# A change to a kernel

A Trainium2 kernel in raw Bass. Each change is traced through the code before it is run; then its result is given, and at the end why.

## The inputs

From the reference program:

~~~python
kernel_name = 'mk_gnn_ffn_d2_gnn_r32_17fb08'
~~~

The reference program's inputs, by name, type and shape:

~~~text
x: float32 [3125, 256]
src: int32 [50000]
dst: int32 [50000]
edge_type_64: int32 [50000]
L0_gnn_W: float32 [256, 256]
L0_gnn_a_src: float32 [8, 32]
L0_gnn_a_dst: float32 [8, 32]
L0_gnn_bias: float32 [256]
L0_ffn_Wr: float32 [256, 8]
L0_ffn_br: float32 [8]
L0_ffn_W1: float32 [8, 256, 512]
L0_ffn_b1: float32 [8, 512]
L0_ffn_W2: float32 [8, 512, 256]
L0_ffn_b2: float32 [8, 256]
L0_ffn_gamma: float32 [256]
L0_ffn_beta: float32 [256]
L1_gnn_query_emb: float32 [256]
L1_gnn_Wq: float32 [256, 256]
L1_gnn_bq: float32 [256]
L1_gnn_Wk: float32 [256, 256]
L1_gnn_bk: float32 [256]
L1_gnn_Wv: float32 [256, 256]
L1_gnn_bv: float32 [256]
L1_gnn_rel_w: float32 [64, 64]
L1_gnn_Wo: float32 [256, 256]
L1_gnn_bo: float32 [256]
L1_gnn_gamma: float32 [256]
L1_gnn_beta: float32 [256]
L1_ffn_router_w: float32 [32, 256]
L1_ffn_router_b: float32 [32]
L1_ffn_W1: float32 [32, 256, 64]
L1_ffn_b1: float32 [32, 64]
L1_ffn_W2: float32 [32, 64, 256]
L1_ffn_b2: float32 [32, 256]
~~~

## The kernel

This version passes the check below. Parts that the changes do not touch are left out, as marked.

~~~python
from contextlib import ExitStack
import numpy as np
import concourse.bass as bass
from concourse import mybir
F32 = mybir.dt.float32
BF16 = mybir.dt.bfloat16
I32 = mybir.dt.int32
U32 = mybir.dt.uint32
ALU = mybir.AluOpType
ACT = mybir.ActivationFunctionType
AX_X = mybir.AxisListType.X
P = 128
N = 3125
E = 50000
D = 256
DC = D // P
WIN = -(-N // P)
# ... lines 18 to 23 left out
BATCH = 16
STEPS = -(-(TILES + WIN - 1) // (2 * BATCH)) * 2 * BATCH
SC = 4
SP = STEPS // SC
NEG = -1e30
BANK = 512
UNR = 5
# ... lines 31 to 37 left out
H1, F1 = 4, 64
# ... lines 39 to 45 stand in the diff
    def enter(self, i, per, trips, first=0):
        self.entered, self.per, self.trips = self.count, per, trips
        self.at = None if isinstance(i, int) else self.count + (i * per if not first else i * per - first * per)
# ... lines 49 to 54 left out
    def inc(self, ins):
        ins.then_inc(self.sem, 1)
        self.count += 1
    def wait(self):
        self.eng.wait_ge(self.sem, self.value())
    def link(self, ins):
        self.inc(ins)
        self.wait()
# ... lines 63 to 66 left out
def wait(eng, sem, value):
    if not isinstance(value, int) or value > 0:
        eng.wait_ge(sem, value)
class Kernel:
    chain = None
    loads = 0
    def expect_loads(self, n):
        self.loads += n
        return 16 * self.loads
# ... lines 76 to 78 left out
def allocate(ctx, nc, k):
    def dram(name, shape, dt):
        return nc.dram_tensor(name, shape, dt).ap()
    def sb(name, shape, dt=F32):
        return ctx.enter_context(nc.sbuf_tensor(name, shape, dt))
    k.dve_steps = ctx.enter_context(nc.semaphore("dve_steps"))
    k.ln_var = ctx.enter_context(nc.semaphore("ln_var"))
# ... lines 86 to 97 stand in the diff
    k.x_rows = dram("x_rows", [NPAD, D], F32)
    slots = WIN + 31
    k.sorted_rows = dram("sorted_rows", [slots * P, COMB], F32)
    k.ident = sb("ident", [P, P])
    k.iota_row = sb("iota_row", [P, P])
    k.iota_col = sb("iota_col", [P, 1])
    k.ones = sb("ones", [P, P])
# ... lines 105 to 120 left out
    def __init__(self, ctx, nc, k, name, turn=0, turns=1):
# ... lines 122 to 126 left out
        self.before, self.turns = k.ln_rounds + turn + 1, turns
# ... lines 128 to 151 left out
        def sb(name, shape, dt=F32):
            return ctx.enter_context(nc.sbuf_tensor(name, shape, dt))
        def ps(name, shape):
            return ctx.enter_context(nc.psum_tensor(name, shape, F32))
        def sem(name):
            return ctx.enter_context(nc.semaphore(name))
        tiles = sb("tiles", [TP, TC, 3, P], I32)
        ends_i = sb("ends_i", [TP, 2, TC], I32)
        ends_w = sb("ends_w", [TP, 2, TC])
        count = sb("count", [TP, TC])
# ... lines 162 to 212 left out
        turned = sem("turned0")
        xt_ready = sem("xt0_ready")
# ... lines 215 to 401 left out
            def turn(w):
                act.wait_ge(turned, w + 1)
                wait(act, mm_done, w + 1 - UNR)
                act.copy(xt[:, w % UNR, :, :], ps_t[w % 2]).then_inc(xt_ready, 1)
            def take(w):
                act.wait_ge(mm_done, w + 1)
                wait(act, h_kept[w // UNR % 2], 32 * (w // XN))
                act.copy(h[:, w % XN, 0:R0], ps_h[w % 2][:, 0:R0])
                act.copy(ad[:, w, :], ps_h[w % 2][:, R0:RW]).then_inc(h_ready, 1)
# ... lines 411 to 450 left out
            def turn(w):
                pe.wait_ge(normed, w + 1)
                wait(pe, xt_ready, w - 1)
                for c in range(DC):
                    mm = pe.transpose(ps_t[w % 2][:, c, :], xn[:, w % XN, c * P:(c + 1) * P], k.ident[:, :])
                mm.then_inc(turned, 1)
# ... lines 457 to 534 left out
GROUP = 4
GROUPS = BATCH // GROUP
BATCHES = STEPS // BATCH
QP = 2
# ... lines 539 to 544 stand in the diff
    def ps(name, shape):
        return ctx.enter_context(nc.psum_tensor(n + name, shape, F32))
    def sem(name):
        return ctx.enter_context(nc.semaphore(n + name))
    R = 3
    two = range(2)
    ring = range(R)
    g = [sb(f"rows{b}", [P, BATCH, R0]) for b in ring]
# ... lines 553 to 559 stand in the diff
    bwd = sb("bwd", [PH, P])
    diff = sb("diff", [PH, P])
# ... lines 562 to 571 left out
    ini2 = sb("ini2", [PH, 2, BATCH])
# ... lines 573 to 581 stand in the diff
    ps_ctx = ps_t[0:PH, A + 2 * BATCH:A + 4 * BATCH]
    ps_fac = ps_t[:, A + 4 * BATCH:A + 4 * BATCH + H]
    look = ps("look", [P, BANK])[:, 0:3 * PH].rearrange("p (s j h) -> p s j h", j=3, h=H)
    steps_in = [sem(f"steps_in{b}") for b in ring]
    rows_in = [sem(f"rows_in{b}") for b in ring]
    masks_ready = sem("masks_ready")
# ... lines 588 to 606 left out
    LAST_BATCH = BATCHES - 1
    BY_ACT = (3,)
# ... lines 609 to 615 stand in the diff
    block = ctx.enter_context(nc.Block())
# ... lines 617 to 625 left out
    def _(sp):
# ... lines 627 to 629 left out
        def load_cut(m):
            steps = k.step_cut[m * BATCH:(m + 1) * BATCH, :]
            sp.dma_start(cut[m % R][:, :],
                         steps.unsqueeze(1).to_broadcast([BATCH, H, P + 4])).then_inc(steps_in[m % R], 16)
        def keep_one_hots(m):
            sp.wait_ge(masks_ready, m + 1)
            sp.dma_start(k.step_to[:, m * BATCH * P:(m + 1) * BATCH * P], to_dst[m % R][:, :]).then_inc(kept[m % 2], 16)
            for q in range(GROUPS):
# ... lines 638 to 648 stand in the diff
                load_cut(m + R)
# ... lines 650 to 655 stand in the diff
            if t >= R * BATCH and t % GROUP == 0:
                pool.wait_ge(summed, t - R * BATCH + GROUP)
# ... lines 658 to 668 left out
    def _(v):
# ... lines 670 to 738 left out
        def values(m, q, half, groups=1):
            if q == half == 0:
                v.wait_ge(prob_in_rows, m + 1)
            lo = q * GROUP + half * GROUP // 2
            steps = slice(lo, lo + GROUP // 2)
            vals = g[m % R][:, steps, 0:D].rearrange("p s (h f) -> p s h f", h=H)
            pr = ps_p.rearrange("p (s h) -> p s h", h=H)[:, steps, :]
            ins = v.tensor_tensor(vals, vals, pr.unsqueeze(3).to_broadcast([P, GROUP // 2, H, F]), ALU.mult)
            if half:
                ins.then_inc(hot_ready, groups)
        def add(m, steps, w):
            for s in steps:
# ... lines 751 to 754 left out
                v.tensor_tensor(acc[:, w[s], :], acc[:, w[s], :], psm[t % NB], ALU.add).then_inc(added, 1)
        def add_bias(r):
            at = slice(r * UNR, (r + 1) * UNR)
            v.wait_ge(bias_in, all_bias_in)
# ... lines 759 to 764 stand in the diff
# ... lines 765 to 821 left out
        values(LAST_BATCH, 0, 1, groups=2)
# ... lines 823 to 827 left out
    def _(act):
        def masks(m):
            if m >= BATCHES:
                return
            act.wait_ge(steps_in[m % R], 32 * (m // R + 1))
            wait_kept(act, m - R)
            act.activation(to_dst[m % R][:, :], rel[m % R][:, :], ACT.Abs, scale=-1.0, bias=k.iota_col[:, 0:1]
                           ).then_inc(distances, 1)
            act.wait_ge(distances, m + 1)
            act.activation(to_dst[m % R][:, :], to_dst[m % R][:, :], ACT.Relu, scale=-1.0, bias=k.ones[:, 0:1]
                           ).then_inc(masks_ready, 1)
        def values(m, steps):
            for s in steps:
                row = g[m % R][:, s, :]
                for h in range(H):
                    x = row[:, h * F:(h + 1) * F]
                    ins = act.activation(x, x, ACT.Copy, scale=row[:, D + h:D + h + 1])
            if steps[-1] == BATCH - 1:
                ins.then_inc(msg_ready, 1)
# ... lines 847 to 849 left out
        def probabilities(m):
            act.wait_ge(diff_ready, m + 1)
            act.activation(prob[0:PH, :], diff[:, :], ACT.Exp).then_inc(prob_ready, 1)
# ... lines 853 to 869 stand in the diff
    def _(pe):
        load_windows = windows(pe, "pe_w")
        def look_up(m, w, steps):
# ... lines 873 to 898 left out
        def sums(m, steps):
            for s in steps:
                t, q = m * BATCH + s, s // GROUP
                if s % GROUP == 0:
                    pe.wait_ge(hot_ready, m * GROUPS + q + 1)
# ... lines 904 to 907 left out
# ... lines 908 to 914 stand in the diff
        turn_probabilities(0)
        look_up(1, load_windows(1), range(BATCH))
# ... lines 917 to 933 stand in the diff
    H, F = H1, F1
    LOTS2 = STEPS // LONG
    PAIRS2 = LONG // QP
    CHUNK = 8
    CHUNKS = STEPS // CHUNK
    CHUNK_PAIRS = CHUNK // QP
# ... lines 940 to 942 left out
    def sb(name, shape, dt=F32):
        return ctx.enter_context(nc.sbuf_tensor(n + name, shape, dt))
    def ps(name, shape):
        return ctx.enter_context(nc.psum_tensor(n + name, shape, F32))
    def sem(name):
        return ctx.enter_context(nc.semaphore(n + name))
    two = range(2)
# ... lines 950 to 952 left out
    spare = k.x[:, :, :].rearrange("p w d -> p (w d)")[:, 0:SPARE * R1].rearrange("p (s r) -> p s r", r=R1)
# ... lines 954 to 959 left out
    def pair_at(t):
        pair = t // QP
        return pair % ROWS_SEMS, 16 * QP * (pair // ROWS_SEMS + 1)
    def pieces(m):
# ... lines 964 to 971 stand in the diff
# ... lines 972 to 983 left out
    node0 = [sb(f"node0_{b}", [H, P]) for b in two]
    ini2 = sb("ini2", [P, 2, LONG])
# ... lines 986 to 992 stand in the diff
# ... lines 993 to 1007 left out
    with_relation = {}
    contexts_made = {}
    ps_t = ps("turned", [P, BANK])
    A = 2 * P
# ... lines 1012 to 1025 stand in the diff
    transposed = sem("transposed")
# ... lines 1027 to 1034 left out
    summed = sem("summed")
# ... lines 1036 to 1042 stand in the diff
        sets = []
# ... lines 1044 to 1049 left out
    def message_by_tensor(eng, t):
        row = rows_at(t, 1)[:, 0, :]
        vals = row[:, D:2 * D].rearrange("p (h f) -> p h f", h=H)
        return eng.tensor_tensor(vals, vals, row[:, plo:plo + H].unsqueeze(2).to_broadcast([P, H, F]), ALU.mult)
    @block.sync
    def _(sp):
# ... lines 1056 to 1068 stand in the diff
                sp.dma_start(node0[m % 2][:, :], k.step_of[0, m * LONG, :].partition_broadcast(H)
                             ).then_inc(labels_in[b], 16)
        def load_hots(g):
            wait(sp, summed, (g - GROUPS + 1) * GROUP)
            sp.dma_start(of_dst[g % GROUPS][:, :, :], k.step_of[:, g * GROUP:(g + 1) * GROUP, :]
                         ).then_inc(hot_in[g % GROUPS], 16)
        def load_cut(m):
            b = m % 2
            steps = k.step_cut[m * LONG:(m + 1) * LONG, :]
# ... lines 1078 to 1142 left out
    @block.vector
# ... lines 1144 to 1160 stand in the diff
            v.wait_ge(looked, m * PAIRS2 + (q + 1))
            keys = rows_at(m * LONG + q * QP, QP)[:, :, 0:D]
            v.tensor_tensor(keys, keys, ps_q[q % 2][:, :, :], ALU.mult).then_inc(look_used, 1)
        def score_reduce(m, q):
            at = slice(q * QP, (q + 1) * QP)
            v.wait_ge(look_used, m * PAIRS2 + (q + 1))
            keys = rows_at(m * LONG + q * QP, QP)[:, :, 0:D]
# ... lines 1168 to 1228 left out
        def add(t, w):
# ... lines 1230 to 1232 left out
            if t % LONG == LONG - 2 and t + 2 < STEPS:
                c.inc(v.tensor_copy(fac[:, :], bank[t % NB][:, FAC:FAC + H]))
            wait(v, added, t)
            v.tensor_tensor(acc[:, w[t % 8], :], acc[:, w[t % 8], :], psm[t % NB], ALU.add).then_inc(added, 1)
# ... lines 1237 to 1252 stand in the diff
            for q in range(PAIRS2):
# ... lines 1254 to 1272 left out
                elif q == 2:
# ... lines 1274 to 1282 stand in the diff
                    w = load_windows(first, 8)
                if q == 2 and m:
                    made = newest_maximum(m)
                elif q == 3:
                    v.wait_ge(k.dve_steps, made)
# ... lines 1288 to 1304 left out
    def _(act):
        def message(t):
# ... lines 1307 to 1309 left out
            for h in range(H):
                x = row[:, D + h * F:D + (h + 1) * F]
                ins = act.activation(x, x, ACT.Copy, scale=row[:, plo + h:plo + h + 1])
            ins.then_inc(msg_ready["act"], 1)
# ... lines 1314 to 1316 left out
        def probabilities(m):
# ... lines 1318 to 1324 stand in the diff
                t = m * LONG + lo
                ins = act.copy(rows_at(t, hi - lo)[:, :, plo:plo + H], turned[:, lo:hi, :])
            ins.then_inc(prob_in_rows, 1)
        def take(t):
            if t not in pool_no:
                return
            j = pool_no[t]
            act.wait_ge(summed, t + 1)
            if j >= NS:
                act.wait_ge(added, by_pool[j - NS] + 1)
            act.copy(taken[j % NS][:, :], psm[t % NB]).then_inc(copied, 1)
        for m in range(LOTS2):
            probabilities(m)
            act.wait_ge(prob_in_rows, m + 1)
# ... lines 1339 to 1346 stand in the diff
    def _(pe):
# ... lines 1348 to 1366 stand in the diff
                for j in range(3):
# ... lines 1368 to 1427 left out
def mix_first(nc, k, a):
    with ExitStack() as ctx:
        def sb(name, shape, dt=F32):
            return ctx.enter_context(nc.sbuf_tensor(name, shape, dt))
        def sem(name):
            return ctx.enter_context(nc.semaphore(name))
        two = range(2)
# ... lines 1435 to 1439 left out
        TB = 4
        ps_t = [ctx.enter_context(nc.psum_tensor(f"ps1_t{i}", [P, BANK], F32)) for i in range(TB)]
        ps_n = [ctx.enter_context(nc.psum_tensor(f"ps1_n{c}", [P, BANK], F32))[:, 0:1] for c in range(DC)]
        ln = k.ln_rounds
# ... lines 1444 to 1451 stand in the diff
            sp.dma_start(k.wr[:, :, :], a["L0_ffn_Wr"].rearrange("(c p) e -> p c e", p=P)).then_inc(k.loads_in, 16)
            sp.dma_start(k.br[:, :], a["L0_ffn_br"].unsqueeze(0)).then_inc(k.loads_in, 16)
        @block.vector
        def _(v):
# ... lines 1456 to 1465 left out
            for r in range(WROUNDS):
# ... lines 1467 to 1488 left out
                for j in range(UNR):
                    ins = v.bn_aggr(k.mv1[:, r * UNR + j, :], stats[b][:, j, :])
                    if j < UNR - 1:
                        c.inc(ins)
                ins.then_inc(k.ln_var, 1)
# ... lines 1494 to 1500 stand in the diff
        def _(act):
            def apply(r, j):
                w = r * UNR + j
                act.activation(xn[r % 2][:, j, :], k.x[:, w, :], ACT.Identity, scale=k.rstd[:, w:w + 1],
# ... lines 1505 to 1519 stand in the diff
                        take(r, j - 2)
                take(r, UNR - 2)
                take(r, UNR - 1)
        @block.tensor
        def _(pe):
            for w in range(WIN):
                rows = LAST if w == WIN - 1 else P
                of = xn[w // UNR % 2][:, w % UNR, :]
                pe.wait_ge(normed, w + 1)
# ... lines 1529 to 1538 stand in the diff
CAPACITY = float(-(-N * 5 // (E0 * 4)))
def route_first(nc, k, a):
    with ExitStack() as ctx:
        def sb(name, shape, dt=F32):
            return ctx.enter_context(nc.sbuf_tensor(name, shape, dt))
        def sem(name):
            return ctx.enter_context(nc.semaphore(name))
# ... lines 1546 to 1551 left out
        ps = ctx.enter_context(nc.psum_tensor("ps_route", [P, BANK], F32))
# ... lines 1553 to 1621 left out
def feed_first(nc, k, a):
    with ExitStack() as ctx:
        def sb(name, shape, dt=F32):
            return ctx.enter_context(nc.sbuf_tensor(name, shape, dt))
        def sem(name):
            return ctx.enter_context(nc.semaphore(name))
# ... lines 1628 to 1659 left out
        def _(sp):
# ... lines 1661 to 1667 left out
            sp.dma_start(beta[:, :], a["L0_ffn_beta"].partition_broadcast(P)).then_inc(loaded, 16)
            for j, name in enumerate("kvq"):
                sp.dma_start(k.wqkv[:, :, j, :], a[f"L1_gnn_W{name}"].rearrange("(c p) f -> p c f", p=P)
                             ).then_inc(k.w_in, 16)
                sp.dma_start(k.bqkv[:, j, :], a[f"L1_gnn_b{name}"].partition_broadcast(P)).then_inc(k.w_in, 16)
# ... lines 1673 to 1680 stand in the diff
            sp.wait_ge(k.w_in, 16 * QKV_LOADS)
# ... lines 1682 to 1686 left out
        def _(pe):
            for i in range(WROUNDS):
                for t in range(UP):
                    ef, half = t // 2, t % 2
# ... lines 1691 to 1731 left out
        def _(v):
# ... lines 1733 to 1760 left out
            for i in range(WROUNDS):
# ... lines 1762 to 1797 left out
                if 0 < i <= NORMED:
                    v.wait_ge(k.ln_std, ln + own_std[i] + 1)
                    c.link(v.reciprocal(rstd3[:, :], std3[:, :]))
                    for j in range(UNR):
                        w = (i - 1) * UNR + j
                        c.inc(v.tensor_scalar(k.xn3[:, w, :], k.x[:, w, :], mv3[:, i - 1, j, 0:1], rstd3[:, j:j + 1],
                                              ALU.subtract, ALU.mult))
                    c.wait()
# ... lines 1806 to 1813 stand in the diff
# ... lines 1814 to 1827 left out
def project_second(nc, k, a):
    with ExitStack() as ctx:
        def sb(name, shape, dt=F32):
            return ctx.enter_context(nc.sbuf_tensor(name, shape, dt))
        def sem(name):
# ... lines 1833 to 1843 stand in the diff
# ... lines 1844 to 1850 left out
        rstd = sb("ln3_rstd", [P, LATE])
        ps_t = [bank(f"ps3_t{i}") for i in range(2)]
# ... lines 1853 to 1860 stand in the diff
        kv_kept = [sem(f"kv_kept{j}") for j in range(2)]
        loaded, all_loaded = k.loads_in, k.expect_loads(2)
# ... lines 1863 to 1918 left out
        def _(v):
            c = k.chain_on(v)
            def statistics():
# ... lines 1922 to 1924 left out
                for j in range(LATE):
                    ins = v.bn_aggr(mv[:, j, :], stats[:, j, :])
# ... lines 1927 to 1938 stand in the diff
                v.tensor_tensor(kv[:, i % KV, :].rearrange("p (a f) -> p a f", a=2),
                                ps_kv[i % 2][:, :].rearrange("p (a f) -> p a f", a=2), b[:, 0:2, :], ALU.add)
                if i >= QR:
                    v.wait_ge(part, part_no[i - QR, 2])
                v.scalar_tensor_tensor(out=q[:, i % QR, :], in0=ps_q[i % 2][:, 0:D], scalar=0.125,
                                       in1=b[:, 2, :], op0=ALU.mult, op1=ALU.add).then_inc(q_ready, 1)
            def subtract(i, t):
# ... lines 1946 to 1948 left out
            for s in range(WIN + 2):
# ... lines 1950 to 1957 left out
# ... lines 1958 to 1974 stand in the diff
                else:
                    act.wait_ge(q_ready, i + 1)
                act.copy(k.q3[:, i, t, :], q[:, i % QR, :]).then_inc(part, 1)
# ... lines 1978 to 1988 left out
        def _(pe):
# ... lines 1990 to 2001 stand in the diff
# ... lines 2002 to 2012 left out
SLOTS = WIN + E1 - 1
# ... lines 2014 to 2017 left out
def mix_second(nc, k, a):
    with ExitStack() as ctx:
        def sb(name, shape, dt=F32):
            return ctx.enter_context(nc.sbuf_tensor(name, shape, dt))
        def sem(name):
            return ctx.enter_context(nc.semaphore(name))
# ... lines 2024 to 2041 left out
        ps_m = [bank(f"ps4_m{i}") for i in range(2)]
# ... lines 2043 to 2047 left out
        xin_in = [sem(f"xin_in{b}") for b in range(2)]
# ... lines 2049 to 2056 stand in the diff
        normed = sem("normed5")
# ... lines 2058 to 2175 left out
# ... lines 2176 to 2185 stand in the diff
                act.activation(std[:, which, lo:hi], mv[:, which, lo:hi, 1], ACT.Sqrt, bias=k.eps[:, 0:1]
# ... lines 2187 to 2216 left out
        def _(pe):
# ... lines 2218 to 2221 left out
            def turn(bank, src):
                for c in range(DC):
# ... lines 2224 to 2230 stand in the diff
                                   start=(c == 0), stop=(c == DC - 1))
                mm.then_inc(mm_done, 1)
            def multiply_messages(r):
# ... lines 2234 to 2241 stand in the diff
            def logits(r, w):
# ... lines 2243 to 2265 left out
        def sb(name, shape, dt=F32):
            return ctx.enter_context(nc.sbuf_tensor("place_" + name, shape, dt))
        def sem(name):
            return ctx.enter_context(nc.semaphore(name))
        before = sb("before", [P, P])
# ... lines 2271 to 2274 left out
        count = sb("count", [P, E1, WIN])
# ... lines 2276 to 2278 left out
        tiles = sb("tiles_f", [P, E1])
# ... lines 2280 to 2367 left out
def feed_second(nc, k, a, out):
    with ExitStack() as ctx:
        def sb(name, shape, dt=F32):
            return ctx.enter_context(nc.sbuf_tensor(name, shape, dt))
        def sem(name):
            return ctx.enter_context(nc.semaphore(name))
# ... lines 2374 to 2386 left out
        ps_h = [bank(f"ps5_h{i}") for i in range(2)]
# ... lines 2388 to 2395 stand in the diff
        hid_t_ready = sem("hid5_t_ready")
# ... lines 2397 to 2453 left out
        def _(act):
            def take_hidden(t):
                act.wait_ge(hid_turned, t + 1)
# ... lines 2457 to 2466 stand in the diff
            take_hidden(SLOTS - 1)
        @block.tensor
        def _(pe):
            load = experts(pe, "pe_expert")
            pe.wait_ge(k.w_in, 16 * (QKV_LOADS + DC + 3))
# ... lines 2472 to 2487 stand in the diff
                                   start=(c == 0), stop=(c == DC - 1))
# ... lines 2489 to 2507 left out
def build(nc, a, out):
    k = Kernel()
    with ExitStack() as ctx:
        def sb(on, name, shape, dt=F32):
            return on.enter_context(nc.sbuf_tensor(name, shape, dt))
        allocate(ctx, nc, k)
# ... lines 2514 to 2525 stand in the diff
            k.by_dst = sb(stage, "ad0", [P, WIN, 3, H0], BF16)
# ... lines 2527 to 2534 left out
            feed_first(nc, k, a)
# ... lines 2536 to 2543 stand in the diff
            k.lg = sb(stage, "logits", [P, WIN, E1])
# ... lines 2545 to 2573 left out
~~~

## The check

Each version is built for the chip and then run in the instruction-level simulator with its race detector on. The run must end, and the outputs must be finite and agree with the reference within bounds. A version can fail by a data race, a semaphore race, a deadlock, NaN or inf, wrong values, a read of memory that it has not written, or a refusal by the build. The simulator fills memory that was never written with NaN and refuses most reads of bytes that still belong to an earlier tile. The race detector takes semaphore waits and drains, with what follows from them, as order. Queue order serves between TensorE's matmuls and transposes, except in the row-tile case below; on another engine it does not order a compute instruction's write after an earlier compute instruction's read, whatever the distance. It also counts as data races, when nothing orders them, two engines on one PSUM bank and 32-partition quadrant, reads included; two matmuls from different row tiles of one tiling mode into one bank and quadrant; and two Pool instructions in which different Q7 cores both read or both write the same 16 partitions, the cores being counted from each operand's start partition. A wait on an engine's compute instruction covers its earlier compute instructions. Most reads of SBUF or PSUM bytes last written under another tensor's name are refused, padding included.

## Change 1, to the kernel above

~~~diff
--- before.py
+++ after.py
@@ -39,7 +39,7 @@
 LONG = 2 * BATCH
 R1 = 2 * D
 X_LOADS = 5
-QKV_LOADS = X_LOADS + 11
+QKV_LOADS = X_LOADS + 9
 class Chain:
     def __init__(self, eng, sem, count=0):
         self.eng, self.sem, self.count, self.at = eng, sem, count, None
@@ -86,12 +86,16 @@
     k.ln_std = ctx.enter_context(nc.semaphore("ln_std"))
     k.ln_rounds = 0
     k.loads_in = ctx.enter_context(nc.semaphore("loads_in"))
+    k.tile_turned = ctx.enter_context(nc.semaphore("tile_turned"))
+    k.tile_copied = ctx.enter_context(nc.semaphore("tile_copied"))
+    k.tiles = 0
     k.edge_rows = dram("edge_rows", [TROWS, 3 * P], I32)
     k.step_rel = dram("step_rel", [STEPS + BATCH, P], BF16)
     k.step_typ = dram("step_typ", [STEPS + BATCH, P], BF16)
     k.step_cut = dram("step_cut", [STEPS, P + 4], F32)
     k.step_to = dram("step_to", [P, STEPS * P], BF16)
     k.step_of = dram("step_of", [P, STEPS, P], F32)
+    k.step_rels = dram("step_rels", [P, STEPS, F1], F32)
     k.h_rows = dram("h_rows", [NPAD, R0], F32)
     k.kv_rows = dram("kv_rows", [NPAD, R1], F32)
     k.xin1_rows = dram("xin1_rows", [NPAD, D], F32)
@@ -539,6 +543,7 @@
 PAIRS = BATCH // QP
 def edges_first(nc, k, a, ctx, accs):
     H, F, PH = H0, F0, BATCH * H0
+    HOTS = (2 + 2 * BATCH) * F1
     n = "e0_"
     def sb(name, shape, dt=F32):
         return ctx.enter_context(nc.sbuf_tensor(n + name, shape, dt))
@@ -553,7 +558,8 @@
     rel = [sb(f"rel{b}", [P, BATCH * P], BF16) for b in ring]
     cut = [sb(f"cut{b}", [PH, P + 4]) for b in ring]
     to_dst = [sb(f"to_dst{b}", [P, BATCH * P], BF16) for b in ring]
-    of_dst = [sb(f"of_dst{q}", [P, GROUP, P]) for q in range(GROUPS)]
+    hots = k.acc1[:, :, :].rearrange("p w r -> p (w r)")[:, HOTS:HOTS + BATCH * P].rearrange("p (s e) -> p s e", e=P)
+    of_dst = [hots[:, q * GROUP:(q + 1) * GROUP, :] for q in range(GROUPS)]
     sc = sb("scores", [P, BATCH, H])
     sc2 = sb("scores2", [P, BATCH, H])
     fwd = sb("fwd", [PH, P])
@@ -573,9 +579,17 @@
     ini = sb("ini", [PH, 2])
     fac = sb("fac", [P, H])
     bias = sb("bias", [P, D])
+    typ_no = sb("typ_no", [P, 1])
+    spare = k.acc1[:, :, :].rearrange("p w r -> p (w r)")
+    relw, rel_r = spare[:, 0:F1], spare[:, F1:2 * F1]
+    rel3 = sb("rel3", [P, 3, F1], BF16)
+    to_typ = [sb(f"to_typ{b}", [P, BATCH // 2 * P], BF16) for b in two]
+    rels = [spare[:, (2 + b * BATCH) * F1:(2 + (b + 1) * BATCH) * F1].rearrange("p (s f) -> p s f", f=F1) for b in two]
     NB = 5
     psm = [ps(f"sum{b}", [P, BANK])[:, 0:R0] for b in range(NB)]
-    ps_p = ps("probabilities", [P, BANK])[:, 0:PH]
+    of_edges = ps("probabilities", [P, BANK])
+    ps_p = of_edges[:, 0:PH]
+    ps_rel = of_edges[:, PH:PH + GROUP * F1].rearrange("p (s f) -> p s f", f=F1)
     ps_t = ps("turned", [P, BANK])
     A = 2 * P
     ps_tip = ps_t[0:H, A:A + 2 * BATCH]
@@ -609,7 +623,15 @@
     BY_POOL = {(m, q): j * 2 + i + 1 for j, m in enumerate((LAST_BATCH - 1, LAST_BATCH)) for i, q in enumerate((1, 2))}
     kept = [sem(f"one_hots_kept{j}") for j in two]
     PER_BATCH = 16 * (1 + GROUPS)
+    rel_in, all_rel_in = k.loads_in, k.expect_loads(2)
     bias_in, all_bias_in = k.loads_in, k.expect_loads(1)
+    typ_in = [sem(f"types_in{b}") for b in two]
+    typ_far = sem("type_distances")
+    typ_ready = sem("types_ready")
+    related = sem("related")
+    rel_copied = sem("relations_copied")
+    rel_kept = [sem(f"relations_kept{b}") for b in two]
+    rel_split = {}
     def wait_kept(eng, m):
         if m >= 0:
             eng.wait_ge(kept[m % 2], PER_BATCH * (m // 2 + 1))
@@ -638,11 +660,27 @@
                 sp.wait_ge(hot_ready, m * GROUPS + q + 1)
                 at = m * BATCH + q * GROUP
                 sp.dma_start(k.step_of[:, at:at + GROUP, :], of_dst[q][:, :, :]).then_inc(kept[m % 2], 16)
+        def load_types(m):
+            for half in two:
+                steps = slice(m * BATCH + half * BATCH // 2, m * BATCH + (half + 1) * BATCH // 2)
+                sp.dma_start(to_typ[m % 2][half * F1:(half + 1) * F1, :],
+                             k.step_typ[steps, :].rearrange("s e -> (s e)").partition_broadcast(F1)
+                             ).then_inc(typ_in[m % 2], 16)
+        def keep_relations(m):
+            sp.wait_ge(rel_copied, (m + 1) * GROUPS)
+            sp.dma_start(k.step_rels[:, m * BATCH:(m + 1) * BATCH, :], rels[m % 2][:, :, :]).then_inc(rel_kept[m % 2], 16)
         for m in ring:
             load_rel(m)
             load_cut(m)
+        for half in two:
+            sp.dma_start(relw[half * F1:(half + 1) * F1, :], a["L1_gnn_rel_w"]).then_inc(rel_in, 16)
+        for m in two:
+            load_types(m)
         sp.dma_start(bias[:, :], a["L0_gnn_bias"].partition_broadcast(P)).then_inc(bias_in, 16)
         for m in range(BATCHES):
+            keep_relations(m)
+            if m + 2 < BATCHES:
+                load_types(m + 2)
             if m + R < BATCHES:
                 sp.wait_ge(diff_ready, m + 1)
                 load_rel(m + R)
@@ -650,6 +688,7 @@
             keep_one_hots(m)
         for m in (BATCHES - 2, BATCHES - 1):
             wait_kept(sp, m)
+            sp.wait_ge(rel_kept[m % 2], 16 * (m // 2 + 1))
     @block.gpsimd
     def _(pool):
         for t in range(STEPS):
@@ -759,6 +798,17 @@
             c.inc(v.tensor_tensor(k.x[:, at, :], k.x[:, at, :], bias[:, :].unsqueeze(1).to_broadcast([P, UNR, D]),
                                   ALU.add))
         load_windows = windows(v, "dve_w")
+        c.link(v.tensor_scalar(typ_no[:, :], k.iota_col[:, 0:1], float(F1), -float(F1), ALU.is_ge, ALU.mult))
+        c.link(v.tensor_tensor(typ_no[:, :], typ_no[:, :], k.iota_col[:, 0:1], ALU.add))
+        rel_split["types"] = c.count
+        v.wait_ge(rel_in, all_rel_in)
+        c.link(v.tensor_scalar(relw[:, :], relw[:, :], 0.2, None, ALU.mult))
+        c.link(v.tensor_copy(rel3[:, 0, :], relw[:, :]))
+        c.link(v.tensor_tensor(rel_r[:, :], relw[:, :], rel3[:, 0, :], ALU.subtract))
+        c.link(v.tensor_copy(rel3[:, 1, :], rel_r[:, :]))
+        c.link(v.tensor_tensor(rel_r[:, :], rel_r[:, :], rel3[:, 1, :], ALU.subtract))
+        c.link(v.tensor_copy(rel3[:, 2, :], rel_r[:, :]))
+        rel_split["parts"] = c.count
         c.inc(v.memset(run[:, 0:1], NEG))
         c.inc(v.memset(back[:, :], NEG))
         c.inc(v.memset(ctxt[:, :, :], NEG))
@@ -853,17 +903,43 @@
             act.wait_ge(prob_turned, m + 1)
             act.copy(g[m % R][:, :, D:D + H],
                      ps_p.rearrange("p (s h) -> p s h", h=H)).then_inc(prob_in_rows, 1)
+        def type_masks(m):
+            if m >= BATCHES:
+                return
+            act.wait_ge(typ_in[m % 2], 32 * (m // 2 + 1))
+            act.activation(to_typ[m % 2][:, :], to_typ[m % 2][:, :], ACT.Abs, scale=-1.0, bias=typ_no[:, 0:1]
+                           ).then_inc(typ_far, 1)
+            act.wait_ge(typ_far, m + 1)
+            act.activation(to_typ[m % 2][:, :], to_typ[m % 2][:, :], ACT.Relu, scale=-1.0, bias=k.ones[:, 0:1]
+                           ).then_inc(typ_ready, 1)
+        def take_relations(m, q):
+            act.wait_ge(related, m * GROUPS + q + 1)
+            if m >= 2 and q == 0:
+                act.wait_ge(rel_kept[m % 2], 16 * (m // 2))
+            act.copy(rels[m % 2][:, q * GROUP:(q + 1) * GROUP, :], ps_rel).then_inc(rel_copied, 1)
         masks(0)
         masks(1)
+        act.wait_ge(k.dve_steps, rel_split["types"])
+        type_masks(0)
+        for q in range(GROUPS):
+            take_relations(0, q)
+        type_masks(1)
         fall_factor(0)
         probabilities(0)
         for m in range(LAST_BATCH):
             masks(m + 2)
+            type_masks(m + 2)
             act.wait_ge(prob_in_rows, m + 1)
-            values(m, range(12, 14))
+            values(m, range(12, 13))
+            take_relations(m + 1, 0)
+            values(m, range(13, 14))
             fall_factor(m + 1)
-            values(m, range(14, 16))
+            values(m, range(14, 15))
+            take_relations(m + 1, 1)
+            values(m, range(15, 16))
+            take_relations(m + 1, 2)
             probabilities(m + 1)
+            take_relations(m + 1, 3)
         act.wait_ge(prob_in_rows, BATCHES)
         values(LAST_BATCH, range(12, 16))
     @block.tensor
@@ -908,7 +984,21 @@
                 wait(pe, added, t - NB + 1)
                 pe.matmul(psm[t % NB], of_dst[q][:, s % GROUP, :], g[m % R][:, s, :], start=True, stop=True
                           ).then_inc(summed, 1)
+        def relate(m, q):
+            if q == 0:
+                pe.wait_ge(typ_ready, m + 1)
+            wait(pe, rel_copied, m * GROUPS + q)
+            for t in range(GROUP):
+                s = q * GROUP + t
+                typ, at = slice(s // 8 * F1, (s // 8 + 1) * F1), s % 8 * P
+                for j in range(3):
+                    mm = pe.matmul(ps_rel[:, t, :], to_typ[m % 2][typ, at:at + P], rel3[typ, j, :],
+                                   start=(j == 0), stop=(j == 2))
+            mm.then_inc(related, 1)
         look_up(0, load_windows(0), range(BATCH))
+        pe.wait_ge(k.dve_steps, rel_split["parts"])
+        for q in range(GROUPS):
+            relate(0, q)
         turn_scores(0)
         turn_tips(0)
         turn_context(0)
@@ -917,17 +1007,22 @@
         for m in range(LAST_BATCH):
             turn_scores(m + 1)
             sums(m, range(0, 2))
+            relate(m + 1, 0)
             turn_tips(m + 1)
             sums(m, range(2, 5))
             w = load_windows(m + 2) if m + 2 < BATCHES else None
             sums(m, range(5, 6))
+            relate(m + 1, 1)
             for s in range(6, 14):
                 sums(m, range(s, s + 1))
                 if s == 7:
                     turn_context(m + 1)
                 look_up(m + 2, w, range(2 * (s - 6), 2 * (s - 6) + 2))
+                if s == 9:
+                    relate(m + 1, 2)
             turn_probabilities(m + 1)
             sums(m, range(14, BATCH))
+            relate(m + 1, 3)
         pe.wait_ge(prob_in_rows, BATCHES)
         sums(LAST_BATCH, range(BATCH))
 def edges_second(nc, k, ctx, acc):
@@ -964,8 +1059,8 @@
         cuts = [s for s in range(QP, LONG, QP) if (m * LONG + s + SHIFT) % SLOTS2 in (0, OWN)]
         return list(zip([0] + cuts, cuts + [LONG]))
     to_dst = [sb(f"to_dst{b}", [P, CHUNK * P], BF16) for b in two]
-    to_typ = [sb(f"to_typ{b}", [P, CHUNK * P], BF16) for b in two]
-    typ_no = sb("typ_no", [P, 1])
+    RR = 2
+    rels = [sb(f"rels{b}", [P, CHUNK, F]) for b in range(RR)]
     cut = [sb(f"cut{b}", [P, P + 4]) for b in two]
     of_dst = [sb(f"of_dst{q}", [P, GROUP, P]) for q in range(GROUPS)]
     sc2 = sb("scores2", [P, LONG, H])
@@ -986,7 +1081,7 @@
     ini = sb("ini", [P, 2])
     fac = sb("fac", [P, H])
     MW = H + D
-    NB = 3
+    NB, LAG = 5, 3
     FAC = MW + 4
     bank = [ps(f"sum{b}", [P, BANK]) for b in range(NB)]
     psm = [b[:, 0:MW] for b in bank]
@@ -1012,14 +1107,11 @@
     ps_tip = ps_t[0:H, A:A + 2 * LONG]
     ps_ctx = ps_t[:, A + 2 * LONG:A + 4 * LONG]
     ps_q = [ps(f"query{b}", [P, QP, D]) for b in two]
-    ps_r = [ps(f"relation{b}", [P, BANK])[:, 0:QP * F].rearrange("p (s f) -> p s f", f=F) for b in two]
     labels_in = [sem(f"labels_in{b}") for b in two]
     cut_in = sem("cut_in")
     hot_in = [sem(f"hot_in{q}") for q in range(GROUPS)]
     rows_in = [sem(f"rows_in{j}") for j in range(ROWS_SEMS)]
     x_back, all_back = k.loads_in, k.expect_loads(1)
-    masks_ready = sem("masks_ready")
-    related = sem("related")
     looked = sem("looked")
     look_used = sem("look_used")
     scored = sem("scored")
@@ -1036,7 +1128,7 @@
     copied = sem("copied")
     added = sem("added")
     def labels_of(h):
-        loads = sum(1 if u % 2 else 4 if u * CHUNK % LONG == 0 else 3 for u in range(h % 2, h + 1, 2))
+        loads = sum(3 if u * CHUNK % LONG == 0 else 2 for u in range(h % 2, h + 1, 2))
         return labels_in[h % 2], 16 * loads
     block = ctx.enter_context(nc.Block())
     def windows(eng, name):
@@ -1056,13 +1148,8 @@
         def load_labels(h):
             b = h % 2
             sp.dma_start(to_dst[b][:, :], k.step_to[:, h * CHUNK * P:(h + 1) * CHUNK * P]).then_inc(labels_in[b], 16)
-            if b:
-                return
-            for half in two:
-                steps = slice((h + half) * CHUNK, (h + half + 1) * CHUNK)
-                sp.dma_start(to_typ[h // 2 % 2][half * F:(half + 1) * F, :],
-                             k.step_typ[steps, :].rearrange("s e -> (s e)").partition_broadcast(F)
-                             ).then_inc(labels_in[b], 16)
+            wait(sp, look_used, (h - 1) * CHUNK_PAIRS)
+            sp.dma_start(rels[h % RR][:, :, :], k.step_rels[:, h * CHUNK:(h + 1) * CHUNK, :]).then_inc(labels_in[b], 16)
             m = h * CHUNK // LONG
             if h * CHUNK % LONG == 0:
                 wait(sp, summed, m * LONG - 2 * LONG)
@@ -1144,17 +1231,16 @@
     def _(v):
         c = k.chain_on(v)
         load_windows = windows(v, "dve_win")
-        def masks(h):
-            v.wait_ge(*labels_of(h))
-            typ = to_typ[h // 2 % 2]
-            v.tensor_scalar(typ[:, :], typ[:, :], typ_no[:, 0:1], None, ALU.is_equal).then_inc(masks_ready, 1)
         def score_add(m, q):
             t = m * LONG + q * QP
             keys = rows_at(t, QP)[:, :, 0:D].rearrange("p s (h f) -> p s h f", h=H)
             at, count = pair_at(t)
-            v.wait_ge(related, m * PAIRS2 + (q + 1))
+            h, s = t // CHUNK, t % CHUNK
+            if s == 0:
+                v.wait_ge(*labels_of(h))
             v.wait_ge(rows_in[at], count)
-            c.inc(v.tensor_tensor(keys, keys, ps_r[q % 2].unsqueeze(2).to_broadcast([P, QP, H, F]), ALU.add))
+            c.inc(v.tensor_tensor(keys, keys, rels[h % RR][:, s:s + QP, :].unsqueeze(2).to_broadcast([P, QP, H, F]),
+                                  ALU.add))
             with_relation[m * PAIRS2 + q] = c.count
         def score_multiply(m, q):
             v.wait_ge(k.dve_steps, with_relation[m * PAIRS2 + q])
@@ -1237,16 +1323,11 @@
         c.link(v.memset(run[:, 0:1], NEG))
         c.link(v.memset(back[:, :], NEG))
         c.inc(v.memset(acc[:, :, :], 0.0))
-        c.link(v.tensor_scalar(typ_no[:, :], k.iota_col[:, 0:1], float(F), -float(F), ALU.is_ge, ALU.mult))
-        c.link(v.tensor_tensor(typ_no[:, :], typ_no[:, :], k.iota_col[:, 0:1], ALU.add))
-        masks(0)
         for q in range(PAIRS2):
             score_add(0, q)
             if q:
                 score_reduce(0, q - 1)
             score_multiply(0, q)
-            if q in (5, 13):
-                masks(q // 4 + 1)
         w = None
         for m in range(LOTS2):
             more = m + 1 < LOTS2
@@ -1274,9 +1355,6 @@
                     context_rows(m, made)
                 elif q == 3:
                     made = reduce_contexts(made)
-                ahead = (m + 1) * LONG // CHUNK + q // 4 + 1
-                if q % 8 == 5 and ahead < CHUNKS:
-                    masks(ahead)
                 if more:
                     score_multiply(m + 1, q)
                 if first >= 0 and first % 8 == 0:
@@ -1318,7 +1396,7 @@
             act.wait_ge(diff_ready, m + 1)
             act.activation(prob[:, :], diff[:, :], ACT.Exp).then_inc(prob_ready, 1)
             if m:
-                take(m * LONG - NB)
+                take(m * LONG - LAG)
             act.wait_ge(transposed, 2 * m + 2)
             turned = ps_t[:, P:2 * P].rearrange("p (s h) -> p s h", h=H)
             for lo, hi in pieces(m):
@@ -1339,8 +1417,8 @@
             for s in range(LONG):
                 t = m * LONG + s
                 message(t)
-                if s > NB:
-                    take(t - NB)
+                if s > LAG:
+                    take(t - LAG)
             if m + 1 < LOTS2:
                 fall_factor(m + 1)
     @block.tensor
@@ -1348,19 +1426,9 @@
         load_windows = windows(pe, "pe_win")
         def look(m, q):
             h, pair = m * LONG // CHUNK + q // CHUNK_PAIRS, m * PAIRS2 + q
-            typ = slice(h % 2 * F, (h % 2 + 1) * F)
             if q % CHUNK_PAIRS == 0:
-                pe.wait_ge(masks_ready, h // 2 + 1)
                 pe.wait_ge(*labels_of(h))
             w = load_windows(m * LONG + q * QP, QP)
-            if pair >= 2:
-                pe.wait_ge(k.dve_steps, with_relation[pair - 2])
-            for t in range(QP):
-                s = q % CHUNK_PAIRS * QP + t
-                for j in range(3):
-                    mm = pe.matmul(ps_r[q % 2][:, t, :], to_typ[h // 2 % 2][typ, s * P:(s + 1) * P],
-                                   k.by_typ[typ, j, :], start=(j == 0), stop=(j == 2))
-            mm.then_inc(related, 1)
             wait(pe, look_used, pair - 1)
             for t in range(QP):
                 s = q % CHUNK_PAIRS * QP + t
@@ -1444,8 +1512,7 @@
         k.ln_rounds += WROUNDS
         shifted = []
         normed = sem("normed1")
-        turned = sem("turned1")
-        xt_ready = sem("xt1_ready")
+        before, k.tiles = k.tiles, k.tiles + WIN
         block = ctx.enter_context(nc.Block())
         @block.sync
         def _(sp):
@@ -1494,7 +1561,7 @@
             scale_of(WROUNDS - 1)
             c.wait()
             shift_of(WROUNDS - 1)
-            v.wait_ge(turned, WIN)
+            v.wait_ge(k.tile_turned, before + WIN)
             for dc in range(DC):
                 c.inc(v.tensor_copy(k.total[:, dc:dc + 1], ps_n[dc]))
         @block.scalar
@@ -1505,15 +1572,15 @@
                                bias=shift[r % 2][:, j:j + 1]).then_inc(normed, 1)
             def take(r, j):
                 w = r * UNR + j
-                act.wait_ge(turned, w + 1)
+                act.wait_ge(k.tile_turned, before + w + 1)
                 act.copy(k.xt[:, :, w * P:(w + 1) * P], ps_t[w % TB][:, 0:D].rearrange("p (c n) -> p c n", c=DC)
-                         ).then_inc(xt_ready, 1)
+                         ).then_inc(k.tile_copied, 1)
             for r in range(WROUNDS):
                 act.wait_ge(k.ln_var, ln + r + 1)
                 act.activation(std[r % 2][:, :], k.mv1[:, r * UNR:(r + 1) * UNR, 1], ACT.Sqrt, bias=k.eps[:, 0:1]
                                ).then_inc(k.ln_std, 1)
                 act.wait_ge(k.dve_steps, shifted[r])
-                wait(act, turned, (r - 1) * UNR)
+                wait(act, k.tile_turned, before + (r - 1) * UNR)
                 for j in range(UNR):
                     apply(r, j)
                     if j > 1:
@@ -1529,10 +1596,10 @@
                 for dc in range(DC):
                     pe.matmul(ps_n[dc], of[0:rows, dc * P:(dc + 1) * P], k.ones[0:rows, 0:1], start=(w == 0),
                               stop=(w == WIN - 1))
-                wait(pe, xt_ready, w - TB + 1)
+                wait(pe, k.tile_copied, before + w - TB + 1)
                 for dc in range(DC):
                     mm = pe.transpose(ps_t[w % TB][:, dc * P:(dc + 1) * P], of[:, dc * P:(dc + 1) * P], k.ident[:, :])
-                mm.then_inc(turned, 1)
+                mm.then_inc(k.tile_turned, 1)
 TOP = 2
 E0, HID = 8, 512
 FC = HID // P
@@ -1673,8 +1740,6 @@
             for c in range(DC):
                 sp.dma_start(k.q01[:, c:c + 1], a["L1_gnn_query_emb"][c * P:(c + 1) * P]
                              .rearrange("(p o) -> p o", o=1)).then_inc(k.w_in, 16)
-            for half in range(2):
-                sp.dma_start(k.relw[half * F1:(half + 1) * F1, :], a["L1_gnn_rel_w"]).then_inc(k.w_in, 16)
             sp.wait_ge(zeros_ready, 2)
             sp.dma_start(k.sorted_rows[:, :].rearrange("(s p) d -> p s d", p=P),
                          zeros[:, :].unsqueeze(1).to_broadcast([P, SLOTS, COMB])).then_inc(k.w_in, 16)
@@ -1806,8 +1871,7 @@
                 if i == WROUNDS - 2:
                     v.wait_ge(k.w_in, 16 * QKV_LOADS)
                     c.inc(v.tensor_scalar(k.q01[:, :], k.q01[:, :], 0.1, None, ALU.mult))
-                    c.inc(v.tensor_scalar(k.bqkv[:, 2, :], k.bqkv[:, 2, :], 0.125, None, ALU.mult))
-                    c.link(v.tensor_scalar(k.relw[:, :], k.relw[:, :], 0.2, None, ALU.mult))
+                    c.link(v.tensor_scalar(k.bqkv[:, 2, :], k.bqkv[:, 2, :], 0.125, None, ALU.mult))
 def feed_forward_tensors(ctx, nc, k):
     def sb(name, shape, dt=F32):
         return ctx.enter_context(nc.sbuf_tensor(name, shape, dt))
@@ -1833,11 +1897,10 @@
             return ctx.enter_context(nc.semaphore(name))
         def bank(name):
             return ctx.enter_context(nc.psum_tensor(name, [P, BANK], F32))
-        w, b, q01, relw = k.wqkv, k.bqkv, k.q01, k.relw
+        w, b, q01 = k.wqkv, k.bqkv, k.q01
         EARLY = NORMED * UNR
         LATE = WIN - EARLY
         KV, QR = 2 * UNR, 6
-        rel_r = sb("rel_r", [2 * F1, F1])
         xn = sb("xn2", [P, LATE, D])
         xb = sb("xb2", [P, 2 * UNR, D])
         bo = sb("bo", [P, D])
@@ -1853,8 +1916,7 @@
         ps_kv = [bank(f"ps3_kv{i}") for i in range(2)]
         ps_q = [bank(f"ps3_q{i}") for i in range(2)]
         normed = sem("normed3")
-        turned = sem("turned3")
-        xt_ready = sem("xt3_ready")
+        before, k.tiles = k.tiles, k.tiles + WIN
         mm_done = sem("mm3_done")
         q_ready = sem("q_ready")
         xb_kept = [sem(f"xb_kept{j}") for j in range(2)]
@@ -1927,12 +1989,6 @@
                     if j < LATE - 1:
                         c.inc(ins)
                 ins.then_inc(k.ln_var, 1)
-            def relations():
-                c.link(v.tensor_copy(k.rel3[:, 0, :], relw[:, :]))
-                c.link(v.tensor_tensor(rel_r[:, :], relw[:, :], k.rel3[:, 0, :], ALU.subtract))
-                c.link(v.tensor_copy(k.rel3[:, 1, :], rel_r[:, :]))
-                c.link(v.tensor_tensor(rel_r[:, :], rel_r[:, :], k.rel3[:, 1, :], ALU.subtract))
-                c.link(v.tensor_copy(k.rel3[:, 2, :], rel_r[:, :]))
             def take(i):
                 v.wait_ge(mm_done, i + 1)
                 wait(v, kv_kept[i // UNR % 2], 32 * (i // KV))
@@ -1958,17 +2014,15 @@
                 elif s <= LATE:
                     v.tensor_scalar(xn[:, s - 1, :], k.x[:, EARLY + s - 1, :], mv[:, s - 1, 0:1], rstd[:, s - 1:s],
                                     ALU.subtract, ALU.mult).then_inc(normed, 1)
-                elif s == LATE + 1:
-                    relations()
         @block.scalar
         def _(act):
             def take(i):
-                act.wait_ge(turned, i + 1)
+                act.wait_ge(k.tile_turned, before + i + 1)
                 wait(act, mm_done, i + 1 - UNR)
                 for c in range(DC):
                     ins = act.activation(xt[:, i % UNR, c, :], ps_t[i % 2][:, c * P:(c + 1) * P], ACT.Identity,
                                          bias=q01[:, c:c + 1])
-                ins.then_inc(xt_ready, 1)
+                ins.then_inc(k.tile_copied, 1)
             def take_part(i, t):
                 if t:
                     act.wait_ge(rest, rest_no[i, t - 1])
@@ -1990,12 +2044,12 @@
             def turn(i):
                 if i >= EARLY:
                     pe.wait_ge(normed, i + 1 - EARLY)
-                wait(pe, xt_ready, i - 1)
+                wait(pe, k.tile_copied, before + i - 1)
                 for c in range(DC):
                     mm = pe.transpose(ps_t[i % 2][:, c * P:(c + 1) * P], normal(i)[:, c * P:(c + 1) * P], k.ident[:, :])
-                mm.then_inc(turned, 1)
+                mm.then_inc(k.tile_turned, 1)
             def multiply(i):
-                pe.wait_ge(xt_ready, i + 1)
+                pe.wait_ge(k.tile_copied, before + i + 1)
                 wait(pe, q_ready, i - 1)
                 for c in range(DC):
                     pe.matmul(ps_kv[i % 2][:, :], xt[:, i % UNR, c, :], w[:, c, 0:2, :].rearrange("p a f -> p (a f)"),
@@ -2049,8 +2103,7 @@
         rwt_t = sem("rw_turned")
         rwt_ready = sem("rwt_ready")
         msg = sem("msg1")
-        m_turned = sem("messages_turned")
-        m_used = sem("messages_used")
+        before, k.tiles = k.tiles, k.tiles + WIN
         mm_done = sem("mm4_done")
         z_done = sem("z1_done")
         shift_ready = sem("shift_ready")
@@ -2176,10 +2229,10 @@
         def _(act):
             def take_messages(r):
                 for w in range(*GROUPS_OF[r]):
-                    act.wait_ge(m_turned, w + 1)
+                    act.wait_ge(k.tile_turned, before + w + 1)
                     wait(act, mm_done, w - RING + 1)
                     act.copy(mt[:, w % RING, :, :], ps_m[w % 2][:, 0:D].rearrange("p (c n) -> p c n", c=DC)
-                             ).then_inc(m_used, 1)
+                             ).then_inc(k.tile_copied, 1)
             def deviation(which, r, count):
                 lo, hi = GROUPS_OF[r]
                 act.wait_ge(var_ready, ln + count)
@@ -2224,7 +2277,7 @@
                     mm = pe.transpose(bank[:, c * P:(c + 1) * P], src[:, c * P:(c + 1) * P], k.ident[:, :])
                 return mm
             def multiply(w):
-                pe.wait_ge(m_used, w + 1)
+                pe.wait_ge(k.tile_copied, before + w + 1)
                 wait(pe, z_done, w // 2 - 2)
                 for c in range(DC):
                     mm = pe.matmul(ps_y[w // 2 % 3][:, w % 2 * D:(w % 2 + 1) * D], mt[:, w % RING, c, :], wo[:, c, :],
@@ -2234,8 +2287,8 @@
                 lo, hi = GROUPS_OF[r]
                 pe.wait_ge(msg, r + 1)
                 for w in range(lo, hi):
-                    wait(pe, m_used, w - 1)
-                    turn(ps_m[w % 2], k.acc1[:, w, H1:H1 + D]).then_inc(m_turned, 1)
+                    wait(pe, k.tile_copied, before + w - 1)
+                    turn(ps_m[w % 2], k.acc1[:, w, H1:H1 + D]).then_inc(k.tile_turned, 1)
                     if w > lo:
                         multiply(w - 1)
                 multiply(hi - 1)
@@ -2388,8 +2441,7 @@
         ps_y = [bank(f"ps5_y{i}") for i in range(2)]
         rows_in = [sem(f"rows5_in{j}") for j in range(FLIGHT)]
         hid_set = sem("hid5_set")
-        turned = sem("turned5")
-        xt_ready = sem("xt5_ready")
+        before, k.tiles = k.tiles, k.tiles + SLOTS
         up = sem("up5")
         hid_ready = sem("hid5_ready")
         hid_turned = sem("hid5_turned")
@@ -2457,10 +2509,10 @@
                 wait(act, down, t - HR + 1)
                 act.activation(hid_t[t % HR][:, :], ps_h[t % 2][:, 0:P], ACT.Relu).then_inc(hid_t_ready, 1)
             for t in range(SLOTS):
-                act.wait_ge(turned, t + 1)
+                act.wait_ge(k.tile_turned, before + t + 1)
                 wait(act, up, t - HR + 1)
                 act.copy(xt[t % HR][:, :, :], ps_t[t % 2][:, 0:D].rearrange("p (c n) -> p c n", c=DC)
-                         ).then_inc(xt_ready, 1)
+                         ).then_inc(k.tile_copied, 1)
                 if t >= 2:
                     take_hidden(t - 2)
             take_hidden(SLOTS - 2)
@@ -2472,16 +2524,16 @@
             e = {}
             def turn(t):
                 pe.wait_ge(rows_in[t % FLIGHT], 16 * (t // FLIGHT + 1))
-                wait(pe, xt_ready, t - 1)
+                wait(pe, k.tile_copied, before + t - 1)
                 for c in range(DC):
                     mm = pe.transpose(ps_t[t % 2][:, c * P:(c + 1) * P], rows[t % IN][:, D + c * P:D + (c + 1) * P],
                                       k.ident[:, :])
-                mm.then_inc(turned, 1)
+                mm.then_inc(k.tile_turned, 1)
             def raise_rows(t):
                 if t % LOAD == 0:
                     for j, x in enumerate(load(t)):
                         e[t + j] = x
-                pe.wait_ge(xt_ready, t + 1)
+                pe.wait_ge(k.tile_copied, before + t + 1)
                 wait(pe, hid_ready, t - 1)
                 for c in range(DC):
                     mm = pe.matmul(ps_u[t % 2][:, 0:HID1], xt[t % HR][:, c, :], k.w1_1[:, c, e[t], :],
@@ -2514,12 +2566,10 @@
         k.w_in = ctx.enter_context(nc.semaphore("w_in"))
         k.acc1 = sb(ctx, "acc1", [P, WIN, H1 + D])
         flat = k.acc1[:, :, :].rearrange("p w r -> p (w r)")
-        lo, mid, hi = DC * 3 * D, (DC + 1) * 3 * D, (DC + 1) * 3 * D + DC
+        lo, mid, normal = DC * 3 * D, (DC + 1) * 3 * D, (DC + 1) * 3 * D + DC
         k.wqkv = flat[:, 0:lo].rearrange("p (c j f) -> p c j f", c=DC, j=3)
         k.bqkv = flat[:, lo:mid].rearrange("p (j f) -> p j f", j=3)
-        k.q01 = flat[:, mid:hi]
-        k.relw = flat[:, hi:hi + F1]
-        normal = hi + F1
+        k.q01 = flat[:, mid:normal]
         assert normal + NORMED * UNR * D <= WIN * (H1 + D)
         k.xn3 = flat[:, normal:normal + NORMED * UNR * D].rearrange("p (w d) -> p w d", d=D)
         with ExitStack() as stage:
@@ -2536,8 +2586,7 @@
         with ExitStack() as stage:
             with ExitStack() as inner:
                 k.q3 = sb(inner, "q3", [P, WIN, 3, D], BF16)
-                k.rel3 = sb(inner, "rel3", [2 * F1, 3, F1], BF16)
-                k.by_dst, k.by_typ = k.q3, k.rel3
+                k.by_dst = k.q3
                 project_second(nc, k, a)
                 edges_second(nc, k, inner, k.acc1)
             k.comb = sb(stage, "comb", [P, WIN, COMB])
~~~

### Trace

1. The hunks in order.
- QKV_LOADS goes from X_LOADS+11 to X_LOADS+9.
- `allocate`: shared semaphores tile_turned and tile_copied, counter k.tiles, DRAM tensor step_rels.
- `edges_first` buffers: of_dst, relw, rel_r and rels become views of k.acc1. rel3, to_typ and typ_no are new. ps_rel shares the PSUM tensor "probabilities" with ps_p.
- `edges_first` semaphores: rel_in, typ_in, typ_far, typ_ready, related, rel_copied, rel_kept.
- SP: type loads, relation stores, relw loads. DVE: typ_no and the three-part split.
- ACT: type_masks and take_relations. PE: relate.
- `edges_second`: typ and relation matmuls removed, rels ring of 2 loaded, NB 5, LAG 3, labels_of recounted.
- mix_first, project_second, mix_second, feed_second: turned/xt_ready pairs (m_turned/m_used in mix_second) become the shared pair with `before`.
- feed_first and build: relw and rel3 dropped.

2. Load count. feed_first keeps 6 kvq loads, 2 q01 loads and 1 zero fill, which makes 9. Two relw loads are gone. `QKV_LOADS = X_LOADS + 9` matches.

3. acc1 views. One partition holds 25*260 = 6500 floats. relw takes 0:64, rel_r 64:128 and rels 128:2176. HOTS = 34*64 = 2176, so hots takes 2176:4224. They are disjoint and in bounds. All carry the name acc1. In build, flat starts at 0 with wqkv, loaded in feed_first. SP waits for rel_kept of the last two batches at its end, so the stores have read rels by then.

4. Types. load_types(m) gives 2 DMAs, 32 increments; type_masks waits for `32 * (m // 2 + 1)`. load_types(m+2) follows keep_relations(m), which waits rel_copied (m+1)*4. ACT copies follow related, so all relate(m, *) reads of to_typ[m%2] are over. typ_no is covered by `rel_split["types"]`, rel3 by `rel_split["parts"]`. This closes.

5. rels reuse in `edges_first`. take_relations(m,0) for m=2 waits rel_kept[0] >= 16, the store of batch 0. For m=3 it is rel_kept[1] >= 16. This closes.

6. Row tiles. relate(m,q) uses partitions 0:64 for q 0,1 and 64:128 for q 2,3, all into ps_rel. Could two row tiles meet in the bank? relate(m,2) first waits rel_copied m*4+2, and that copy waited for relate(m,1). The next batch's q=0 waits on q=3's copy likewise. Closed.

7. Deadlock in `edges_first`. relate(m+1,1) needs take(m+1,0), which stands behind prob_in_rows and values 12 on ACT. relate(m+1,2) needs take(m+1,1), after fall_factor(m+1); turn_tips(m+1) and turn_context(m+1) stand earlier on PE. relate(m+1,3) needs take(m+1,2), ahead of probabilities(m+1) on ACT. SP's keep_relations(m) needs take(m,3), issued in ACT's loop m-1; type_masks(m+2) in loop m needs load_types(m+2) right behind it. No cycle appears in the printed lines.

8. The shared bank. ps_p is `of_edges[:, 0:PH]` and ps_rel is `of_edges[:, PH:PH + GROUP * F1]`, one bank and all four quadrants. Who touches ps_p? PE in turn_probabilities, ACT by `act.copy(g..., ps_p...)`, and DVE in values: `pr = ps_p.rearrange(...)`, then a tensor_tensor with pr as input. Who touches ps_rel? PE in relate and ACT in take_relations. The Trainium skill's PSUM page keys collisions on bank and quadrant, disjoint columns and read against read included, so DVE and the new accesses need an order.

9. Take m=0 in the loop. ACT runs probabilities(1): its copy raises prob_in_rows to 2. The next ACT instruction is take_relations(1,3), which waits `related` >= 8 and reads ps_rel. DVE's values(1,0,0) waits only `prob_in_rows, m + 1` = 2, then reads ps_p. Does anything make DVE wait for that copy? Its signal is rel_copied = 8. The readers of rel_copied are SP in keep_relations and PE in relate. The DVE hunks add no wait on it, and unchanged left-out lines cannot name a new semaphore.

10. Could DVE learn of it indirectly? PE waits for rel_copied 8 at relate(2,0), which stands after sums(1, range(0,2)). That needs hot_ready 5, given by DVE after values(1,0,1), so it comes too late. SP waits at keep_relations(1); what follows on SP is load_types(3), load_rel, load_cut and the one-hot stores. DVE lines that might wait on those are partly left out. Later ACT signals are masks(3), but for the last batch masks(m+2) returns at once and no loads follow.

11. The last batch makes this sharper. With m = LAST_BATCH-1, take_relations(LAST_BATCH,3) is followed on ACT only by the wait on prob_in_rows and values(LAST_BATCH, 12..15), which signal msg_ready. The printed consumer side for group 3 is separate from values(LAST_BATCH,0,*), which gates only on prob_in_rows. SP's last keep_relations leads to the relation store and final one-hot store. Neither is a natural predecessor of DVE's first value multiply.

12. Is the opposite order possible, DVE's read before the take? The take waits related for group 3. PE issues relate(m+1,3) after sums(m,14..15), whose hot_ready is of batch m, and after turn_probabilities(m+1). None of these follows values(m+1,0,0). So the pair is open both ways.

13. The PE side. relate(m+1,0) follows sums(m,0..1), which waited hot_ready m*4+1. DVE's values(m,1,*) raises hot_ready to m*4+2, awaited only at s=4, behind relate(m+1,0). relate writes the bank while DVE may read ps_p for groups 1 and 2. typ_ready and rel_copied, its two other waits, come from ACT work before values(m,12). This pair is also open on the printed lines; the left-out waits of turn_scores could only help if DVE had finished values(m,1) before scoring. relate(m+1,2), after s=9, is behind hot_ready m*4+3 and is fine.

14. `edges_second`. PSUM is 5 sums, turned and 2 query banks: 8. load_labels(h) waits look_used (h-1)*4; the last score_add on rels[h%2] is pair (h-1)*4-1, followed by its multiply. labels_of gives 2 per chunk, 3 with node0. For h=0 that is 48 and for h=1 it is 32. Closed. LAG 3 is at most NB 5.

15. Shared tile semaphores. The totals per phase are WIN, WIN, WIN, SLOTS; each `before` is the sum of the earlier ones. wait(pe, k.tile_copied, before + w - TB + 1) at w=0 asks less than before, which is already met. Phases end in a Block. Closed.

16. Weighing. Space growth is small and the new operands look legal: bf16 by bf16 matmuls, fp32 in PSUM. The new columns in the "probabilities" bank are the fault: ACT's take_relations(m+1,3) against DVE's values(m+1,0,0), and PE's relate(m+1,0) against values(m,1,*), with no wait between. The forecast is a data race on a PSUM bank.

Verdict before the run: it fails with a data race (chance of passing: 8 in 100).

### Result

The version failed with a semaphore race.

~~~text
SemaphoreRace: DVE (I-2685) waits for semaphore $103 loads_in >= 176, which can be met by SP (I-876) (incremented it to 160), SP (I-877) (incremented it to 176) and also by SP (I-877) (incremented it to 176), SP (I-882) (incremented it to 192): on hardware the wait may pass after either.
~~~

## Trying a fix

DVE's wait for `loads_in` >= 176 is `v.wait_ge(rel_in, all_rel_in)`. SP (I-876) and SP (I-877) are the two `relw` loads, raising it to 160 and 176; SP (I-882), raising it to 192, is the bias load. SP issues it without waiting for DVE or `relw`, so its increment may replace one of theirs. The line `rel_in, all_rel_in = k.loads_in, k.expect_loads(2)` set this off. A repair must count all three loads in one total; that needs no new semaphore. The bank fault of steps 8 to 13 remains open: PE's `relate(m + 1, 3)` may also meet ACT's `ps_p` copy. All four relations therefore go after `sums(m, 13)`, behind DVE's multiplies, and their takes before `probabilities(m + 1)`, whose exponential `turn_probabilities` likely awaits.

~~~diff
--- before.py
+++ after.py
@@ -624,6 +624,6 @@
     kept = [sem(f"one_hots_kept{j}") for j in two]
     PER_BATCH = 16 * (1 + GROUPS)
-    rel_in, all_rel_in = k.loads_in, k.expect_loads(2)
-    bias_in, all_bias_in = k.loads_in, k.expect_loads(1)
+    rel_in, all_rel_in = k.loads_in, k.expect_loads(3)
+    bias_in, all_bias_in = rel_in, all_rel_in
     typ_in = [sem(f"types_in{b}") for b in two]
     typ_far = sem("type_distances")
@@ -931,14 +931,10 @@
             type_masks(m + 2)
             act.wait_ge(prob_in_rows, m + 1)
-            values(m, range(12, 13))
-            take_relations(m + 1, 0)
-            values(m, range(13, 14))
+            values(m, range(12, 14))
             fall_factor(m + 1)
-            values(m, range(14, 15))
-            take_relations(m + 1, 1)
-            values(m, range(15, 16))
-            take_relations(m + 1, 2)
+            values(m, range(14, 16))
+            for q in range(GROUPS):
+                take_relations(m + 1, q)
             probabilities(m + 1)
-            take_relations(m + 1, 3)
         act.wait_ge(prob_in_rows, BATCHES)
         values(LAST_BATCH, range(12, 16))
@@ -1008,10 +1004,8 @@
             turn_scores(m + 1)
             sums(m, range(0, 2))
-            relate(m + 1, 0)
             turn_tips(m + 1)
             sums(m, range(2, 5))
             w = load_windows(m + 2) if m + 2 < BATCHES else None
             sums(m, range(5, 6))
-            relate(m + 1, 1)
             for s in range(6, 14):
                 sums(m, range(s, s + 1))
@@ -1019,9 +1013,8 @@
                     turn_context(m + 1)
                 look_up(m + 2, w, range(2 * (s - 6), 2 * (s - 6) + 2))
-                if s == 9:
-                    relate(m + 1, 2)
+            for q in range(GROUPS):
+                relate(m + 1, q)
             turn_probabilities(m + 1)
             sums(m, range(14, BATCH))
-            relate(m + 1, 3)
         pe.wait_ge(prob_in_rows, BATCHES)
         sums(LAST_BATCH, range(BATCH))
~~~

The wait now needs 192, which only all three loads together reach, and SP issues them without needing DVE. In the shared bank, relations follow the hot_ready waits of batch m, and their copies precede the exponential that gates the next turn. That exponential already held PE at this place, so no new cycle appears. The risks are left-out DVE readers of ps_p, SBUF space, and another race that the first message hid. Chance of passing: 72 in 100.

The patched version passed the check.

The pass confirms that one total for the three loads removes the reported semaphore race (not run on a chip). The split now waits for the bias load too. The moved relations give up their interleaving with the sums and with ACT's values; no run tested that move alone, so neither its need nor its effect is proven. "That exponential already held PE at this place" guesses at the left-out lines of `turn_probabilities`, and "behind DVE's multiplies" rests in part on DVE's left-out calls of `values`. "A repair must count all three loads in one total" is too strict: a semaphore of its own for the bias load, or a bias load ordered after the split's wait or after the completion of the `relw` loads, would also meet the rule; neither was run.

## Why change 1 failed

The deciding rule is that a wait on a counter which DMA loads raise by equal amounts is sound only if each increment that it did not count comes after the wait, or after the increments that it counted. The Trainium skill's DMA page gives the same rule for silicon: with two DMAs in flight on one semaphore, a wait can pass before the earlier one has fully landed. By that page `relw` could be scaled and split while partly stale.

Before the change, the bias was the only load that the printed lines of `edges_first` put on `loads_in`, and its wait asked for the total that included it.

The trace in hindsight. Step 1 listed `rel_in` among the new semaphores, although it is only another name for `k.loads_in`, and no later step opened its definition. Step 4 then closed `rel3` by `rel_split["parts"]` without testing the wait in front of the split. The next definition, for `bias_in`, uses the same `k.loads_in`, and the SP hunk issues the bias load after `relw` with only `load_types` between. Those lines gave the race before the run.

The bank fault that steps 8 to 13 suspect is a different one. The failing run's message neither confirms nor refutes it, and the patched version changed the order at the bank together with the wait, so its pass does not settle the question. Step 16 was wrong to forecast the bank race as the result: the message names a semaphore race on `loads_in`.

To carry over. When a change adds loads on a counting semaphore that other loads share, resolve each alias to the real semaphore and check whether a later DMA on it can be in flight while an intermediate total is awaited. Reserve and await the group as one total, give the later load a semaphore of its own, or order it behind the wait or behind the completion of the loads that the wait counts.
